# A change to a kernel

A Trainium2 kernel in raw Bass. Each change is traced through the code before it is run; then its result is given, and at the end why.

## The inputs

From the reference program:

~~~python
kernel_name = 'mk_macaron_d1_jaxref_r8_187b8b'
~~~

The reference program's inputs, by name, type and shape:

~~~text
L0_attn_x: float32 [4, 1024, 128]
L0_attn_Wq: float32 [128, 128]
L0_attn_Wk: float32 [128, 128]
L0_attn_Wv: float32 [128, 128]
L0_attn_Wo: float32 [128, 128]
L0_ffn_wqkv: float32 [2, 128, 1536]
L0_ffn_q_scale: float32 [2, 64]
L0_ffn_k_scale: float32 [2, 64]
L0_ffn_wo: float32 [2, 512, 128]
L0_ffn_ln_g: float32 [2, 128]
L0_ffn_ln_b: float32 [2, 128]
L0_ffn_w1: float32 [2, 128, 682]
L0_ffn_b1: float32 [2, 682]
L0_ffn_w2: float32 [2, 341, 128]
L0_ffn_b2: float32 [2, 128]
~~~

## The kernel

This version passes the check below. Parts that the changes do not touch are left out, as marked.

~~~python
from contextlib import ExitStack
import numpy as np
import concourse.bass as bass
from concourse import mybir
F32 = mybir.dt.float32
BF16 = mybir.dt.bfloat16
ALU = mybir.AluOpType
ACT = mybir.ActivationFunctionType
AX = mybir.AxisListType.X
P = 128
B, S = 4, 1024
NT = S // P
TOK = B * S
FH, FD = 8, 64
INNER = FH * FD
# ... lines 16 to 21 left out
CHN = [min(P, HID - P * j) for j in range(CH)]
GH, GD = 16, 8
LN_EPS = 1e-5
BLOCKS = 8
CW = TOK // BLOCKS
# ... lines 27 to 39 left out
class Count:
    def __init__(self, sem, per, by=1, first=1):
        self.sem, self.per, self.by, self.first = sem, per, by, first
    def at(self, layer, n, c):
        return (layer * NT + n) * (self.per * self.by) + (self.first + c * self.by)
def need(eng, count, layer, n, c):
    v = count.at(layer, n, c)
    if not isinstance(v, int) or v > count.first:
        eng.wait_ge(count.sem, v)
def program(nc, x, wqkv, qkscale, wo, w1, w2, cols, rope_cos, rope_sin, bandmask, identb_d, identf_d,
            gw, g_cos, g_sin, causal, stack_ones, out):
    ctx = ExitStack()
    with ctx:
        def sb(name, shape, dt=F32):
            return ctx.enter_context(nc.sbuf_tensor(name, shape, dt))
        def sem(name):
            return ctx.enter_context(nc.semaphore(name))
# ... lines 57 to 62 left out
        ones = sb("ones", [P, P])
# ... lines 64 to 66 left out
        eps = sb("eps", [P, 1])
# ... lines 68 to 80 left out
        qkn = sb("qkn", [P, 2, 2 * INNER])
        t1 = sb("t1", [P, 2, 2 * INNER])
        t2 = sb("t2", [P, 2, 2 * INNER])
# ... lines 84 to 92 left out
        h1 = sb("h1", [P, CW])
        hc = sb("hc", [P, CW])
        hq = sb("hq", [P, CW])
        rstd = sb("rstd", [P, CW])
        hn = sb("hn", [P, CW])
        gel = sb("gel", [P, CH, CW])
        act_t = sb("act_t", [P, CH, CW])
        ps = [ctx.enter_context(nc.psum_tensor(f"ps{i}", [P, 2, 512], F32)) for i in range(2)]
        psr = ctx.enter_context(nc.psum_tensor("psr", [P, 4, 512], F32))
        ps_qk, ps_s = ps
# ... lines 103 to 109 left out
        qst = [slots(t) for t in (prT[:].rearrange("p a u k -> p (a u k)"), qkn[:].rearrange("p a d -> p (a d)"),
# ... lines 111 to 113 left out
        parts = [t.bitcast(BF16)[:, 0:6 * CW].rearrange("p (a j t) -> p a j t", a=2, j=3)
                 for t in (qT[:].rearrange("p b j q -> p (b j q)"), oT[:].rearrange("p j b q -> p (j b q)"),
                           o_all[:, 0:3 * CW], o_all[:, 3 * CW:6 * CW])]
        resid = [t.rearrange("p (a t) -> p a t", a=2) for t in (sqk[:], o_all[:, 6 * CW:8 * CW])]
        y_flat, t1_flat, t2_flat = (t[:].rearrange("p a t -> p (a t)") for t in (y_in, t1, t2))
        def pT(kt, heads, lo, hi):
            n, c = S - kt * P, heads[0]
            if kt == 6:
                buf, at = y_flat, 3 * S
            elif kt == 7:
                buf, at = t2_flat, 3 * 512
            elif kt % 2 == 0:
                buf, at = y_flat, 0
            else:
                buf, at, c = (t1_flat, t2_flat)[c // 2], 0, c % 2
            return buf[:, at + c * n:at + (c + len(heads)) * n].rearrange("p (c n) -> p c n", n=n)[:, :, lo:hi]
        acc = ps_s
# ... lines 131 to 195 left out
        n_mean = sem("n_mean")
        n_cen = sem("n_cen")
        n_sq = sem("n_sq")
        n_var = sem("n_var")
        n_log = sem("n_log")
        n_rstd = sem("n_rstd")
        n_out = sem("n_out")
# ... lines 203 to 253 left out
        def steps(eng, step, layer0):
            for lay in range(layer0, layer0 + DEPTH):
                for n in range(2):
                    step((layer0, lay, n))
                with eng.Fori(2, NT - 1) as n:
# ... lines 259 to 270 left out
        def halves(m):
            return ((slice(0, 64), bass.ds(m * P, P)), (slice(64, P), bass.ds(m * P + 1, P)))
        def chunks(t):
            return t[:].rearrange("p a (c t) -> p (a c) t", t=CW)
# ... lines 275 to 307 left out
        def order(i):
# ... lines 309 to 311 left out
            for s, stream in enumerate(streams):
                at = 0.0
                for n, (cost, names) in enumerate(stream):
                    placed.append((at / whole[s] if whole[s] else n / 100, s, n, names))
                    at += cost
# ... lines 317 to 324 left out
        def max_slot(name):
            return psr[:, 2 * (RING1.index(name) % 2):2 * (RING1.index(name) % 2) + 2, :]
        def exp_slot(name):
            slot = SLOT2[RING2.index(name)]
            return ps_qk[:, slot, :] if slot < 2 else psr[:, slot - 2, :]
# ... lines 330 to 333 left out
        def max_slot_free(eng, name):
            at = RING1.index(name)
            if at >= 2:
                kind, g, *k = RING1[at - 2]
# ... lines 338 to 341 left out
        def exp_slot_free(eng, name):
            at = RING2.index(name)
            if SLOT2[at] >= 2 and GONE2[at] is None:
                eng.wait_ge(nT_sb, GROUPS)
            if GONE2[at] is not None:
                kind, g, k = RING2[GONE2[at]]
# ... lines 348 to 351 left out
        JOBS = [("v", 0), ("o2", 0), ("qkt", 0), ("qkt", 1), ("g", 0), ("g", 1), ("pt", 0), ("pt", 1), ("g", 2),
                ("v", 1), ("o2", 1), ("qkt", 2), ("qkt", 3), ("a", 0), ("a", 1), ("pt", 2), ("pt", 3), ("a", 2),
                ("v", 2), ("o2", 2), ("qkt", 4), ("qkt", 5), ("w2", 0), ("pt", 4), ("pt", 5), ("wo", 0),
                ("v", 3), ("o2", 3), ("qkt", 6), ("qkt", 7), ("mean", 0), ("pt", 6), ("pt", 7), ("var", 0), None, None]
        BANKS = 4
        FREED = {"qkt": qkt_sb, "pt": pt_sb, "o2": o2_sb, "g": gelu_done, "a": glu_done, "w2": yo_done, "wo": y1_done,
                 "mean": hc_done, "var": lnv_done}
        SLOT_LAG = {"qkt": (2, 1), "pt": (2, 2), "o2": (1, 3)}
        STEP_LAG = {"v": 0, "g": 2, "a": 2, "w2": 2, "wo": 1, "mean": 1, "var": 1}
        def bank(kind, number):
            return psr[:, JOBS.index((kind, number)) % BANKS, :]
        def bank_free(eng, cur, kind, number):
            at = JOBS.index((kind, number))
            for places in range(BANKS, 3 * len(JOBS), BANKS):
                gone, j = divmod(len(JOBS) - 1 - at + places, len(JOBS))
# ... lines 367 to 370 left out
                if kind_j in SLOT_LAG:
# ... lines 372 to 374 left out
                    done = per * ((slot - lag) % B) + half + 1
                else:
                    tile = back(cur, gone + STEP_LAG[kind_j])
                    done = number_j + 1
                if tile is not None:
                    if kind_j == "v":
                        need(eng, v_sb[number_j], *tile, 1)
                    else:
                        need(eng, FREED[kind_j], *tile, done)
# ... lines 384 to 386 left out
        def _(sp):
# ... lines 388 to 393 left out
            with sp.Fori(0, NT // 2) as i:
                for u in range(2):
                    sp.wait_ge(xt_ps, 2 * i + u + 1)
                    sp.dma_start(prT[:, u, 0:B, :], x[:, bass.ds((2 * i + u) * P, P), :].rearrange("b p d -> p b d")).then_inc(x_in[u], 16)
# ... lines 398 to 445 left out
            def store_parts(n):
# ... lines 447 to 450 left out
                heads, at = slice(b * GH, (b + 1) * GH), slice(u * CW, (u + 1) * CW)
                sp.dma_start(scratch_q[heads, :, :, at], parts[n % 4][:, 0, :, :]).then_inc(gparts_out[n % 4], 16)
                for j in range(3):
                    sp.dma_start(scratch_k[heads, j, :, at], parts[n % 4][:, 1, j, :]).then_inc(gparts_out[n % 4], 16)
            def load_ones(d):
                sp.dma_start(kst[d][9 * GD:9 * GD + 3, :, :],
                             stack_ones.unsqueeze(1).broadcast_to([3, GROUP, S])).then_inc(tail_in[d], 16)
            def load_stacks(g):
                if g >= DEEP:
                    sp.wait_ge(p2_ps, exp_count(g - DEEP, len(EXP_JOBS) - 1))
                for c in range(GROUP):
                    head = g * GROUP + c
                    q = scratch_q[head:head + 1, :, :, :].rearrange("o d j t -> (o d j) t").unsqueeze(0)
                    sp.dma_start(qst[g % DEEP][0:9 * GD, c, :], q.broadcast_to([3, 3 * GD, S])).then_inc(st_in[g % DEEP][c], 16)
                    k = scratch_k[head:head + 1, :, :, :].rearrange("o j d t -> (o j d) t").unsqueeze(1)
                    sp.dma_start(kst[g % DEEP][0:9 * GD, c, :], k.broadcast_to([3 * GD, 3, S])).then_inc(st_in[g % DEEP][c], 16)
            def store_max(g):
                sp.wait_ge(nT_sb, g + 1)
                for c in range(GROUP):
                    sp.dma_start(qst[g % DEEP][9 * GD:9 * GD + 3, c, :], nT[3 * NT * c:3 * NT * (c + 1), g % 2, :]).then_inc(nT_in[g % 2], 16)
            for b in range(B):
                need(sp, v_lo[b], DEPTH, 0, 1)
                need(sp, v_hi[b], DEPTH, 0, 0)
            for n in range(2 * B):
                store_parts(n)
                if n in (1, 3):
                    for k in (n - 1, n):
                        sp.wait_ge(gparts_out[k], 64)
                    load_ones(n // 2)
                    load_stacks(n // 2)
            for k in range(4):
                sp.wait_ge(gparts_out[k], 128)
            load_ones(2)
            load_stacks(2)
            store_max(0)
            for i in range(GROUPS):
                if 1 <= i < GROUPS - 2:
                    load_stacks(i + 2)
                if i + 1 < GROUPS:
                    store_max(i + 1)
            load_attention(DEPTH)
            load_wo(DEPTH)
            load_mlp(DEPTH)
            steps(sp, step, DEPTH)
            with sp.Fori(0, NT // 2) as i:
                for u in range(2):
                    sp.wait_ge(o_sb, 2 * i + u + 3)
                    sp.dma_start(out[:, bass.ds((2 * i + u) * P, P), :].rearrange("b p d -> p b d"), pr[:, u, 0:B, :]).then_inc(o_out[u], 16)
            for u in range(2):
                sp.wait_ge(o_out[u], 16 * (NT // 2 + 1))
        @block.tensor
        def _(pe):
            for c in credits["tensor"]:
                pe.sem_inc(c.sem, 1)
            pe.wait_ge(const_in, 96)
            pe.wait_ge(memsets, N_MEMSET)
            with pe.Fori(0, NT // 2) as i:
                for u in range(2):
                    pe.wait_ge(x_in[u], 16 * i + 16)
                    pe.wait_ge(xt_sb, 2 * i + u + 1)
                    for b in range(B):
# ... lines 512 to 525 stand in the diff
                def project_v(s):
                    bank_free(pe, cur, "v", s)
                    pe.matmul(bank("v", s), hs[:, s, :], wqkv_s[:, 2 * INNER:], start=True, stop=True).then_inc(v_ps.sem, 1)
                def project_qk(s):
                    if s == 0:
                        if isinstance(tile0[1], int) and tile0[1] == 0:
                            pe.wait_ge(wqkv_in, 16 * (tile0[0] + 1))
                        need(pe, hs_ready, *tile0, 1)
                    need(pe, qkn_done, *tile0, s)
                    for j in range(2):
                        last = pe.matmul(ps_qk[:, j, :], hs[:, s, :], wqkv_s[:, j * INNER:(j + 1) * INNER],
                                         start=True, stop=True)
                    last.then_inc(qk_ps.sem, 1)
                def turn_qk(s):
                    tile, b = item(cur, s, 1)
                    if tile is None:
                        return
                    for j in range(2):
                        need(pe, (rot_done, rotk_done)[j], *tile, b + 1)
                        bank_free(pe, cur, "qkt", 2 * s + j)
                        for i in range(PAIRS):
                            last = pe.transpose(bank("qkt", 2 * s + j)[:, i * P:(i + 1) * P],
                                                t1[:, b % 2, j * INNER + i * P:j * INNER + (i + 1) * P], identf[:])
                        last.then_inc(qkt_ps.sem, 1)
                def scores(s):
                    tile, b = item(cur, s, 1)
                    if tile is None:
                        return
                    need(pe, exp_done, *tile, b)
                    for i in range(2):
                        if i == 1:
                            need(pe, qkt_sb, *tile, 2 * b + 2)
                        pe.matmul(ps_s[:, i, :], identb[:], mask[:, bass.ds(tile[1], 1), :].broadcast_to([P, PAIRS, P]),
                                  start=True, stop=False, skip_group_check=True)
                    for j in range(PAIRS):
                        for w in range(2):
                            for i in range(2):
                                last = pe.matmul(ps_s[w * 64:(w + 1) * 64, i, j * P:(j + 1) * P],
                                                 qT[i * 64:(i + 1) * 64, b, j, w * 64:(w + 1) * 64],
                                                 kT[i * 64:(i + 1) * 64, b, j, w * WIN:w * WIN + P],
                                                 start=False, stop=(j == PAIRS - 1), skip_group_check=True)
                    last.then_inc(s_ps.sem, 1)
                def turn_probs(s):
                    tile, b = item(cur, s, 2)
                    if tile is None:
                        return
                    for h in range(2):
                        need(pe, p_norm, *tile, 2 * b + h + 1)
                        bank_free(pe, cur, "pt", 2 * s + h)
                        for i in range(4):
                            last = pe.transpose(bank("pt", 2 * s + h)[:, i * P:(i + 1) * P], pr[:, b % 2, 4 * h + i, :],
                                                identf[:])
                        last.then_inc(pt_ps.sem, 1)
                def weigh_values(s):
                    tile, b = item(cur, s, 3)
                    if tile is None:
                        return
                    need(pe, v_lo[b], *tile, 1)
                    need(pe, v_hi[b], *tile, 1)
                    bank_free(pe, cur, "o2", s)
# ... lines 586 to 626 left out
                def mean():
                    if tile1 is None:
                        return
                    need(pe, y1_done, *tile1, 1)
                    bank_free(pe, cur, "mean", 0)
                    pe.matmul(bank("mean", 0), ones[:], y_att[:, :, bass.ds(tile1[1] * P, P)], start=True, stop=True).then_inc(mean_ps.sem, 1)
                def variance():
                    if tile1 is None:
                        return
                    need(pe, hq_done, *tile1, 1)
                    bank_free(pe, cur, "var", 0)
                    pe.matmul(bank("var", 0), ones[:], hq[:], start=True, stop=True).then_inc(var_ps.sem, 1)
                for s in range(B):
# ... lines 640 to 651 left out
                    if s == 3:
                        mean()
# ... lines 654 to 663 left out
                    if s == 3:
                        variance()
# ... lines 666 to 671 left out
            pe.wait_ge(n_out, 1 + 2 * BLOCKS)
            for n in range(2 * B):
                z = y_in[:, n // 2, 1 + n % 2 * CW:1 + (n % 2 + 1) * CW]
                upto(pe, grot, 2 * n - 1)
                for j in range(2):
                    last = pe.matmul(ps_qk[:, j, :], gw_s[:, j, :], z, start=True, stop=True)
                last.then_inc(gqk_ps, 1)
                upto(pe, grot, 2 * n)
                for j in range(2):
                    last = pe.matmul(ps_s[:, j, :], gw_s[:, 2 + j, :], z, start=True, stop=True)
                last.then_inc(gqk_ps, 1)
                upto(pe, gv_sb, n - 1)
                for i in range(4):
                    last = pe.matmul(psr[:, n % 2, i * P:(i + 1) * P], z[:, i * P:(i + 1) * P], gw_s[:, 4, :],
# ... lines 686 to 717 left out
                for n, c in enumerate(heads):
                    own = where[:, n * (hi - lo):(n + 1) * (hi - lo)]
                    last = pe.matmul(own, kst[g % DEEP][0:9 * GD + 3, c, kt * P:(kt + 1) * P],
                                     qst[g % DEEP][0:9 * GD + 3, c, kt * P + lo:kt * P + hi], start=True, stop=lo > 0)
                    if lo == 0:
                        last = pe.matmul(own[:, 0:P], identb[:], causal_s[:, 1, :], start=False, stop=True)
                last.then_inc(p2_ps, 1)
            def products(g, kt, half):
                if kt == 0 and half == 0:
                    pe.wait_ge(vh_done, g + 1)
                    pe.wait_ge(zero_done, 1)
                if kt == 0:
                    upto(pe, acc_done, 2 * (g - 1) + half + 1)
                pe.wait_ge(p2_exp, exp_count(g, FIRST[kt + 1] - 1))
                lo = max(kt * P, half * 512)
                for c in range(GROUP):
                    last = pe.matmul(acc[32 * c:32 * c + VW, half, lo - half * 512:512], vh[:, g % 2, c, kt, :],
                                     pT(kt, (c,), lo - kt * P, (half + 1) * 512 - kt * P), start=(kt == 0),
                                     stop=(kt == 4 * half + 3), skip_group_check=True)
                last.then_inc(pv_ps if half else pv_lo, 1)
            def turn_products(g, half):
                exp_slot_free(pe, ("fin", g, half))
                pe.wait_ge(acc_done, 2 * g + half + 1)
                for t in range(4):
                    last = pe.transpose(exp_slot(("fin", g, half))[:, t * P:(t + 1) * P],
                                        acc_sb[:, half * 512 + t * P:half * 512 + (t + 1) * P], identf[:])
                last.then_inc(fin_ps, 1)
            for kind, g, *k in SCHEDULE:
                if kind == "max":
                    max_job(g, *k)
                if kind == "nT":
                    turn_maxima(g)
                if kind == "exp":
                    exp_job(g, *k)
                if kind == "pv":
                    products(g, *k)
                if kind == "fin":
                    turn_products(g, *k)
            with pe.Fori(0, NT // 2) as i:
                for u in range(2):
                    pe.wait_ge(w_stage, 2 * i + u + 1)
                    pe.wait_ge(w_tsb, 2 * i + u + 1)
                    for b in range(B):
                        last = pe.transpose(ps_qk[:, u, b * P:(b + 1) * P], t1[:, u, b * P:(b + 1) * P], identf[:])
                    last.then_inc(w_tps, 1)
                    pe.wait_ge(w_tsb, 2 * i + u + 3)
                    pe.wait_ge(w_done, 2 * i + u + 1)
                    pe.matmul(ps_s[:, u, :], gw_s[:, 5, :], t2[:, u, 0:CW], start=True, stop=True).then_inc(w_ps, 1)
            pe.wait_ge(w_done, NT + 2)
            norm(2, xf)
            steps(pe, step, DEPTH)
            with pe.Fori(0, NT // 2) as i:
                for u in range(2):
                    pe.wait_ge(o_stage, 2 * i + u + 1)
                    pe.wait_ge(o_sb, 2 * i + u + 1)
                    for b in range(B):
                        last = pe.transpose(ps_qk[:, u, b * P:(b + 1) * P], prT[:, u, b, :], identf[:])
                    last.then_inc(o_ps, 1)
        @block.vector
# ... lines 777 to 783 stand in the diff
            dve.memset(ones[:], 1.0 / P).then_inc(memsets, 1)
            dve.memset(eps[:], LN_EPS).then_inc(memsets, 1)
            dve.memset(tiny[:], 1e-37).then_inc(memsets, 1)
            for y in (y_in, y_att, y_mid):
                dve.memset(y[:, :, 0:1], 0.0).then_inc(memsets, 1)
            dve.memset(w2_s[:, 2, :], 0.0).then_inc(memsets, 1)
            dve.memset(hs[:], 0.0).then_inc(memsets, 1)
# ... lines 791 to 811 stand in the diff
                need(dve, qk_ps, lay, n, 0)
                if isinstance(n, int):
                    if lay % DEPTH:
                        need(dve, yo_done, lay - 1, n, 2)
                    else:
                        dve.wait_ge(n_out, 1 + BLOCKS * (2 * (lay // DEPTH) + 1))
                dve.tensor_copy(hs[:], y[:, :, bass.ds(n * P, P)]).then_inc(hs_ready.sem, 1)
            def step(cur):
                ahead, tile0, tile1, tile2 = (back(cur, d) for d in range(-1, 3))
                def sum_exponentials(s):
                    tile, b = item(cur, s, 2)
                    if tile is None:
                        return
                    need(dve, exp_done, *tile, b + 1)
                    dve.tensor_reduce(psum_e[:, b % 2, 0, :], pr[:, b % 2, :, :], axis=AX, op=ALU.add).then_inc(esum_done.sem, 1)
                def reciprocals(s):
                    tile, b = item(cur, s, 2)
                    if tile is None:
                        return
                    need(dve, esum_done, *tile, b + 1)
                    need(dve, p_norm, *tile, 2 * (b - 1))
                    dve.reciprocal(psum_e[:, b % 2, 1, :], psum_e[:, b % 2, 0, :]).then_inc(rsum_done.sem, 1)
                def keep_values(s):
                    if tile0 is None:
                        return
                    need(dve, v_ps, *tile0, s + 1)
                    need(dve, v_lo[s], *tile0, 1)
                    dve.tensor_copy(vown[:, s, :], bank("v", s)).then_inc(v_sb[s].sem, 1)
                def squares(s):
                    need(dve, sq_done, *tile0, s + 1)
                    dve.tensor_reduce(ss[:], sqk[:].rearrange("p (h d) -> p h d", d=FD), axis=AX,
                                      op=ALU.add).then_inc(ss_red.sem, 1)
                def normalise(s):
                    u = s % 2
                    need(dve, rn_done, *tile0, s + 1)
                    need(dve, t2_done, *tile0, 2 * s - 2)
                    need(dve, t1_done, *tile0, s - 1)
                    dve.scalar_tensor_tensor(out=qkn[:, u, :].rearrange("p (h d) -> p h d", d=FD),
                                             in0=rn[:].unsqueeze(2).broadcast_to([P, 2 * FH, FD]), scalar=1e12,
                                             in1=ps_qk[:].rearrange("p a (h d) -> p (a h) d", d=FD),
                                             op0=ALU.min, op1=ALU.mult).then_inc(qkn_done.sem, 1)
                def rope_cosines(s):
                    u = s % 2
                    need(dve, qkn_done, *tile0, s + 1)
                    need(dve, tab_scaled, *tile0, 2)
                    need(dve, qkt_ps, *tile0, 2 * (s - 2) + 2)
                    dve.tensor_tensor(t1[:, u, :].rearrange("p (a h d) -> p a h d", a=2, d=FD),
                                      qkn[:, u, :].rearrange("p (a h d) -> p a h d", a=2, d=FD),
                                      rope_n[:, 0, :, :].unsqueeze(2).broadcast_to([P, 2, FH, FD]),
                                      ALU.mult).then_inc(t1_done.sem, 1)
                def rope_sum(s):
                    u = s % 2
                    need(dve, t2_done, *tile0, 2 * s + 2)
                    need(dve, t1_done, *tile0, s + 1)
                    dve.tensor_tensor(t1[:, u, 0:INNER], t1[:, u, 0:INNER], t2[:, u, 0:INNER], ALU.add).then_inc(rot_done.sem, 1)
                def maxima(s):
                    tile, b = item(cur, s, 1)
                    if tile is None:
                        return
                    need(dve, s_ps, *tile, b + 1)
                    need(dve, exp_done, *tile, b - 1)
                    dve.tensor_reduce(nmax[:, b % 2, :], ps_s[:].rearrange("p a (u k) -> p (a u) k", k=P), axis=AX,
                                      op=ALU.max, negate=True).then_inc(max_done.sem, 1)
                def gated(j):
# ... lines 876 to 879 left out
                    dve.scalar_tensor_tensor(out=act_t[0:CHN[j], j, :], in0=bank("a", j)[0:CHN[j], :],
                                             scalar=cols_s[0:CHN[j], j:j + 1], in1=gel[0:CHN[j], j, :],
                                             op0=ALU.add, op1=ALU.mult).then_inc(glu_done.sem, 1)
                def layer_out():
# ... lines 884 to 888 left out
                    if lay % DEPTH == 0:
                        for rows, at in halves(m):
                            last = dve.scalar_tensor_tensor(out=y_mid[rows, :, at], in0=pv[rows], scalar=cols_s[rows, 8:9],
                                                            in1=y_att[rows, :, at], op0=ALU.add, op1=ALU.add)
# ... lines 893 to 895 left out
                    for rows, at in halves(m):
                        last = dve.scalar_tensor_tensor(out=hv[rows], in0=pv[rows], scalar=cols_s[rows, 8:9],
                                                        in1=y_att[rows, :, at], op0=ALU.add, op1=ALU.add)
                    last.then_inc(yo_done.sem, 1)
                    need(dve, yo_done, lay, m, 1)
                    xv = xT[:, :, bass.ds(m * P, P)]
                    dve.scalar_tensor_tensor(out=xv, in0=hv, scalar=0.5, in1=xv, op0=ALU.mult,
                                             op1=ALU.add).then_inc(yo_done.sem, 1)
                def attention_out():
# ... lines 905 to 909 left out
                    for rows, at in halves(m):
                        last = dve.tensor_tensor(y_att[rows, :, at], bank("wo", 0)[rows].rearrange("p (b t) -> p b t", b=B),
                                                 y[rows, :, at], ALU.add)
                    last.then_inc(y1_done.sem, 1)
                def centre():
# ... lines 915 to 919 left out
                    dve.tensor_tensor(hc[:].rearrange("p (b t) -> p b t", b=B), y_att[:, :, bass.ds(tile1[1] * P, P)],
                                      bank("mean", 0).rearrange("p (b t) -> p b t", b=B), ALU.subtract).then_inc(hc_done.sem, 1)
                def layer_norm():
# ... lines 923 to 926 left out
                    dve.tensor_tensor(hc[:], hc[:], rstd[:], ALU.mult).then_inc(hn_done.sem, 1)
# ... lines 928 to 930 left out
                    dve.tensor_scalar(hn[:], hc[:], cols_s[:, 6:7], cols_s[:, 7:8], ALU.mult,
# ... lines 932 to 973 left out
            def rotated(n, dst, src, tab, part):
                dve.wait_ge(gqk_ps, 2 * n + part + 1)
                upto(dve, gp1, n - 1)
                dve.tensor_tensor(v3(dst, n % 2), src[:], tab[:, n % 2 * CW:(n % 2 + 1) * CW].unsqueeze(1).broadcast_to([P, 2, CW]),
                                  ALU.mult).then_inc(grot, 1)
            def keep_projected_values(n):
                b, u = divmod(n, 2)
                dve.wait_ge(gv_ps, n + 1)
                dve.tensor_scalar(
                    v_all[:, b * S:(b + 1) * S].rearrange("p (h t d) -> p t h d", h=GH, t=NT)[:, 4 * u:4 * u + 4, :, :],
                    psr[:, u, :].rearrange("p (t h d) -> p t h d", t=4, d=GD), 1.0, None, ALU.mult).then_inc(gv_sb, 1)
            for n in range(2 * B + 1):
                if n < 2 * B:
                    rotated(n, t1, ps_qk, gcos, 0)
                if n > 0:
                    dve.wait_ge(gp1, n)
                    upto(dve, gp2, n - 2)
                    dve.tensor_tensor(resid[(n - 1) % 2], v3(t1, (n - 1) % 2), parts[(n - 1) % 4][:, :, 0, :],
                                      ALU.subtract).then_inc(gr1, 1)
                if n < 2 * B:
                    rotated(n, t2, ps_s, gsin, 1)
                if n > 0:
                    dve.wait_ge(gp2, n)
                    dve.tensor_tensor(parts[(n - 1) % 4][:, :, 2, :], resid[(n - 1) % 2], parts[(n - 1) % 4][:, :, 1, :],
                                      ALU.subtract).then_inc(gp3, 1)
# ... lines 999 to 1014 left out
            def split_maxima(g, op):
# ... lines 1016 to 1020 left out
                elif op == 1:
                    dve.wait_ge(n1_done, g + 1)
                    dve.tensor_tensor(nres[:], whole, part[:, :, 0, :], ALU.subtract).then_inc(r1_done, 1)
# ... lines 1024 to 1026 left out
                else:
                    dve.wait_ge(n2_done, g + 1)
                    dve.tensor_tensor(part[:, :, 2, :], nres[:], part[:, :, 1, :], ALU.subtract).then_inc(n3_done, 1)
            def keep_turned(g):
                dve.wait_ge(nT_ps, g + 1)
                if g >= 2:
                    dve.wait_ge(nT_in[g % 2], 64 * (g // 2))
                dve.tensor_copy(nT[:, g % 2, :], max_slot(("nT", g))[0:GROUP * 3 * NT, 0, 0:P // 2].bitcast(BF16)).then_inc(nT_sb, 1)
            def finish(g, half):
                where = exp_slot(("fin", g, half)).rearrange("p (t c w) -> p t c w", c=GROUP, w=32)
                dve.wait_ge(fin_ps, 2 * g + half + 1)
                upto(dve, o_done, 2 * g + half - 1)
                dve.reciprocal(orec[:, half, :, :], where[:, :, :, GD]).then_inc(orec_done, 1)
                dve.wait_ge(orec_done, 2 * g + half + 1)
                dve.tensor_tensor(
                    o_all[:, g * GROUP * NT * GD:(g + 1) * GROUP * NT * GD].rearrange("p (c t d) -> p t c d", c=GROUP, d=GD)[:, 4 * half:4 * half + 4, :, :],
                    where[:, :, :, 0:GD], orec[:, half, :, :].unsqueeze(3).broadcast_to([P, NT // 2, GROUP, GD]),
                    ALU.mult).then_inc(o_done, 1)
            for kind, g, *k in SCHEDULE:
                if kind == "max":
                    maxima_of(g, *k)
                if kind == "split":
                    split_maxima(g, *k)
                if kind == "nT":
                    keep_turned(g)
                if kind == "fin":
                    finish(g, *k)
            with dve.Fori(0, NT // 2) as i:
                for u in range(2):
                    dve.wait_ge(w_tps, 2 * i + u + 1)
                    dve.wait_ge(o_done, 2 * GROUPS)
                    dve.tensor_scalar(t1[:, u, 0:CW].rearrange("p (b h d) -> p b h d", b=B, d=GD),
                                      o_all.rearrange("p (b h t d) -> p b h t d", b=B, h=GH, d=GD)[:, :, :, bass.ds(2 * i + u, 1), :].rearrange("p b h o d -> p b h (o d)"),
                                      1.0, None, ALU.mult).then_inc(w_stage, 1)
                for u in range(2):
                    dve.wait_ge(w_ps, 2 * i + u + 1)
                    xv = xT[:, :, bass.ds((2 * i + u) * P, P)]
                    dve.tensor_tensor(xv, xv, ps_s[:, u, :].rearrange("p (b t) -> p b t", b=B), ALU.add).then_inc(w_done, 1)
            dve.wait_ge(w_done, NT + 2)
            for y in (y_in, y_att, y_mid):
                dve.memset(y[:, :, 0:1], 0.0).then_inc(zero_done, 1)
            dve.wait_ge(zero_done, 4)
            norm(2, xf, y_in, True)
            stage(DEPTH, 0)
            steps(dve, step, DEPTH)
            with dve.Fori(0, NT // 2) as i:
                for u in range(2):
                    dve.wait_ge(o_ps, 2 * i + u + 1)
                    dve.tensor_scalar(prT[:, u, 0:B, :], xT[:, :, bass.ds((2 * i + u) * P, P)], 1.0, None, ALU.mult).then_inc(o_stage, 1)
        @block.scalar
        def _(act):
            for c in credits["scalar"]:
                act.sem_inc(c.sem, 1)
            act.sem_inc(xt_sb, 2)
            act.sem_inc(o_sb, 2)
            act.wait_ge(memsets, N_MEMSET)
            with act.Fori(0, NT // 2) as i:
                for u in range(2):
                    act.wait_ge(xt_ps, 2 * i + u + 3)
# ... lines 1086 to 1103 stand in the diff
                    if tile0 is None:
                        return
                    need(act, v_ps, *tile0, s + 1)
                    need(act, v_lo[s], *tile0, 1)
                    act.activation(vown[:, s, :], bank("v", s), ACT.Copy).then_inc(v_sb[s].sem, 1)
                def keep_outputs(s):
                    tile, b = item(cur, s, 3)
                    if tile is None:
                        return
                    need(act, wo_ps, *tile, 0)
                    need(act, o2_ps, *tile, b + 1)
                    act.activation(oT[:, :, b, :], bank("o2", s).rearrange("p (j q) -> p j q", j=PAIRS),
                                   ACT.Copy).then_inc(o2_sb.sem, 1)
                def squares(s):
                    if tile0 is None:
                        return
                    need(act, qk_ps, *tile0, s + 1)
                    need(act, ss_red, *tile0, s)
                    act.activation(sqk[:], ps_qk[:].rearrange("p a c -> p (a c)"), ACT.Square).then_inc(sq_done.sem, 1)
                def inverse_norms(s):
                    if tile0 is None:
                        return
                    need(act, ss_red, *tile0, s + 1)
                    act.activation(lnss[:], ss[:], ACT.Ln, bias=tiny[:]).then_inc(rn_log.sem, 1)
                    need(act, rn_log, *tile0, s + 1)
                    act.activation(rn[:], lnss[:], ACT.Exp, scale=-0.5).then_inc(rn_done.sem, 1)
                def keep_qk(s):
                    tile, b = item(cur, s, 1)
                    if tile is None:
                        return
                    need(act, qkt_ps, *tile, 2 * b + 1)
                    act.activation(qT[:, b, :, :], bank("qkt", 2 * s).rearrange("p (j q) -> p j q", j=PAIRS),
                                   ACT.Copy).then_inc(qkt_sb.sem, 1)
                    need(act, qkt_ps, *tile, 2 * b + 2)
                    need(act, k_carry, *tile, b + 1)
                    act.activation(kT[:, b, :, WIN:WIN + P], bank("qkt", 2 * s + 1).rearrange("p (j t) -> p j t", j=PAIRS),
                                   ACT.Copy).then_inc(qkt_sb.sem, 1)
                def keep_probs(s):
                    tile, b = item(cur, s, 2)
                    if tile is None:
                        return
                    need(act, o2_ps, *tile, b - 1)
                    for h in range(2):
                        need(act, pt_ps, *tile, 2 * b + h + 1)
                        act.activation(prT[:, b % 2, 4 * h:4 * h + 4, :].rearrange("p u q -> p (u q)"),
                                       bank("pt", 2 * s + h), ACT.Copy).then_inc(pt_sb.sem, 1)
                def exponentials(s):
                    tile, b = item(cur, s, 1)
                    if tile is None:
                        return
                    u = b % 2
                    need(act, max_done, *tile, b + 1)
                    need(act, pt_ps, *tile, 2 * (b - 2) + 2)
                    for j in range(UNITS):
                        last = act.activation(pr[:, u, j, :], ps_s[:, j // 4, (j % 4) * P:(j % 4 + 1) * P], ACT.Exp,
                                              bias=nmax[:, u, j:j + 1])
                    last.then_inc(exp_done.sem, 1)
                def gelu(j):
                    if tile2 is None:
                        return
                    need(act, g_ps, *tile2, j + 1)
                    act.activation(gel[0:CHN[j], j, :], bank("g", j)[0:CHN[j], :], ACT.Gelu,
                                   bias=cols_s[0:CHN[j], 3 + j:4 + j]).then_inc(gelu_done.sem, 1)
                def square_centred():
# ... lines 1168 to 1170 left out
                    act.activation(hq[:], hc[:], ACT.Square).then_inc(hq_done.sem, 1)
                def deviation():
# ... lines 1173 to 1175 left out
                    act.activation(hq[:], bank("var", 0), ACT.Ln, bias=eps[:]).then_inc(lnv_done.sem, 1)
                    need(act, lnv_done, *tile1, 1)
                    act.activation(rstd[:], hq[:], ACT.Exp, scale=-0.5).then_inc(rstd_done.sem, 1)
# ... lines 1179 to 1206 left out
            for n in range(2 * B + 1):
# ... lines 1208 to 1210 left out
                if n < 2 * B:
# ... lines 1212 to 1214 left out
                    act.activation(parts[n % 4][:, :, 0, :], v3(t1, n % 2), ACT.Copy).then_inc(gp1, 1)
            act.wait_ge(gp3, 2 * B)
            def exponentials_of(g, k):
# ... lines 1218 to 1223 left out
                act.activation(pT(kt, heads, lo, hi), exp_slot(("exp", g, k))[:, 0:len(heads) * (hi - lo)].rearrange("p (c n) -> p c n", c=len(heads)),
                               ACT.Exp, scale=float(GD) ** -0.5).then_inc(p2_exp, 1)
# ... lines 1226 to 1237 left out
            with act.Fori(0, NT // 2) as i:
                for u in range(2):
                    act.wait_ge(w_tps, 2 * i + u + 3)
                    act.activation(t2[:, u, 0:CW], ps_qk[:, u, :], ACT.Copy).then_inc(w_tsb, 1)
# ... lines 1242 to 1244 left out
            with act.Fori(0, NT // 2) as i:
                for u in range(2):
                    act.wait_ge(o_ps, 2 * i + u + 3)
                    act.wait_ge(o_out[u], 16 * i + 16)
                    act.activation(pr[:, u, 0:B, :].rearrange("p b t -> p (b t)"), ps_qk[:, u, :], ACT.Copy).then_inc(o_sb, 1)
        @block.gpsimd
        def _(pool):
            for c in credits["gpsimd"]:
                pool.sem_inc(c.sem, 1)
            pool.sem_inc(xt_ps, 2)
            pool.sem_inc(o_ps, 2)
            for c in (w_tps, w_tsb, w_done):
                pool.sem_inc(c, 2)
            for u in range(2):
                pool.sem_inc(o_out[u], 16)
            def scale_tables(lay, n):
# ... lines 1261 to 1263 left out
                for i, tab in enumerate((ropec, ropes)):
                    pool.tensor_tensor(rope_n[:, i, :, :], tab[:, bass.ds(n, 1), :, :].rearrange("p o a d -> p (o a) d"),
                                       scl[:, i, :, :], ALU.mult).then_inc(tab_scaled.sem, 1)
            def step(cur):
                def carry_keys(tile, b):
                    pool.tensor_copy(kT[:, b, :, 0:WIN], kT[:, b, :, P:P + WIN]).then_inc(k_carry.sem, 1)
                for s in range(B):
# ... lines 1271 to 1273 left out
                    if tile is not None:
                        need(pool, rsum_done, *tile, b + 1)
                        for h in range(2):
                            half = pr[:, b % 2, 4 * h:4 * h + 4, :]
                            pool.tensor_tensor(half, half, psum_e[:, b % 2, 1, 4 * h:4 * h + 4].unsqueeze(2).broadcast_to([P, 4, P]),
                                               ALU.mult).then_inc(p_norm.sem, 1)
                    tile = back(cur, 0)
                    if tile is not None:
# ... lines 1282 to 1285 left out
                        for a in range(2):
                            src = qkn[:, u, :].rearrange("p (a h d) -> p a h d", a=2, d=FD)[:, :, :, (1 - a) * 32:(2 - a) * 32]
                            dst = t2[:, u, :].rearrange("p (a h d) -> p a h d", a=2, d=FD)[:, :, :, a * 32:(a + 1) * 32]
                            tab = rope_n[:, 1, :, a * 32:(a + 1) * 32].unsqueeze(2).broadcast_to([P, 2, FH, 32])
                            pool.tensor_tensor(dst, src, tab, ALU.mult).then_inc(t2_done.sem, 1)
# ... lines 1291 to 1294 left out
                        pool.tensor_tensor(t1[:, u, INNER:], t1[:, u, INNER:], t2[:, u, INNER:], ALU.add).then_inc(rotk_done.sem, 1)
                        carry_keys(tile, s)
            steps(pool, step, 0)
            for n in range(2 * B):
                pool.wait_ge(grot, 2 * n + 2)
                pool.tensor_tensor(t1[:, n % 2, :], t1[:, n % 2, :], t2[:, n % 2, :], ALU.add).then_inc(gsum, 1)
# ... lines 1301 to 1313 left out
def rope_tables():
# ... lines 1315 to 1320 left out
    scale = (base[None, :] ** power[:, None]).astype(np.float32)
    cos, sin = np.cos(freqs), np.sin(freqs)
    both = lambda a, b: np.stack([np.concatenate([a * scale * 8.0, b * scale * 8.0], 1),
                                  np.concatenate([a / scale, b / scale], 1)], 1)
# ... lines 1325 to 1339 left out
def kernel(L0_attn_x, L0_attn_Wq, L0_attn_Wk, L0_attn_Wv, L0_attn_Wo, L0_ffn_wqkv, L0_ffn_q_scale, L0_ffn_k_scale,
# ... lines 1341 to 1366 left out
    arrays["stack_ones"] = np.ones((3, S), ml_dtypes.bfloat16)
# ... lines 1368 to 1373 left out
~~~

## The check

Each version is built for the chip and then run in the instruction-level simulator with its race detector on. The run must end, and the outputs must be finite and agree with the reference within bounds. A version can fail by a data race, a semaphore race, a deadlock, NaN or inf, wrong values, a read of memory that it has not written, or a refusal by the build. The simulator fills memory that was never written with NaN and refuses most reads of bytes that still belong to an earlier tile.

## Change 1, to the kernel above

~~~diff
--- before.py
+++ after.py
@@ -512,14 +512,22 @@
                         last = pe.transpose(ps_qk[:, u, b * P:(b + 1) * P], prT[:, u, b, :], identf[:])
                     last.then_inc(xt_ps, 1)
             def norm(k, src):
-                with pe.Fori(0, BLOCKS // 4) as i:
-                    for u in range(4):
-                        pe.wait_ge(n_cen, 1 + k * BLOCKS + 4 * i)
-                        pe.matmul((ps_qk, ps_s)[u // 2][:, u % 2, :], ones[:], src[:, bass.ds((4 * i + u) * CW, CW)],
-                                  start=True, stop=True).then_inc(n_mean, 1)
-                    for u in range(4):
-                        pe.wait_ge(n_sq, k * BLOCKS + 4 * i + u + 1)
-                        pe.matmul(psr[:, u, :], ones[:], chunks(t1)[:, u, :], start=True, stop=True).then_inc(n_var, 1)
+                def mean(c):
+                    if c >= 4:
+                        pe.wait_ge(n_cen, k * BLOCKS + c - 3)
+                    pe.matmul((ps_qk, ps_s)[c % 4 // 2][:, c % 2, :], ones[:], src[:, c * CW:(c + 1) * CW],
+                              start=True, stop=True).then_inc(n_mean, 1)
+                def variance(c):
+                    pe.wait_ge(n_sq, k * BLOCKS + c + 1)
+                    if c >= 4:
+                        pe.wait_ge(n_log, k * BLOCKS + c - 3)
+                    pe.matmul(psr[:, c % 4, :], ones[:], chunks(t1)[:, c % 4, :], start=True, stop=True).then_inc(n_var, 1)
+                for c in range(4):
+                    mean(c)
+                for c in range(BLOCKS):
+                    variance(c)
+                    if c + 4 < BLOCKS:
+                        mean(c + 4)
             xf = xT[:, :, :].rearrange("p b t -> p (b t)")
             def step(cur):
                 tile0, tile1, tile2 = (back(cur, d) for d in range(3))
@@ -777,7 +785,6 @@
         def _(dve):
             for c in credits["vector"]:
                 dve.sem_inc(c.sem, 1)
-            dve.sem_inc(n_cen, 1)
             dve.sem_inc(n_out, 1)
             for buf in (kT[:], vown[:], vprev[:]):
                 dve.memset(buf, 0.0).then_inc(memsets, 1)
@@ -791,21 +798,26 @@
             dve.wait_ge(memsets, N_MEMSET)
             dve.wait_ge(const_in, 96)
             def norm(k, src, dst, skewed):
-                done = 1 + k * BLOCKS
-                with dve.Fori(0, BLOCKS // 4) as i:
-                    for u in range(4):
-                        dve.wait_ge(n_mean, k * BLOCKS + 4 * i + u + 1)
-                        dve.wait_ge(n_out, done + 4 * i)
-                        dve.tensor_tensor(chunks(qkn)[:, u, :], src[:, bass.ds((4 * i + u) * CW, CW)],
-                                          (ps_qk, ps_s)[u // 2][:, u % 2, :], ALU.subtract).then_inc(n_cen, 1)
-                    for u in range(4):
-                        dve.wait_ge(n_rstd, k * BLOCKS + 4 * i + u + 1)
-                        dve.wait_ge(n_cen, done + 4 * i + u + 1)
-                        for rows, at in ((slice(0, 64), 0), (slice(64, P), 1)) if skewed else ((slice(0, P), 1),):
-                            last = dve.tensor_tensor(
-                                dst[rows, bass.ds(2 * i + u // 2, 1), at + (u % 2) * CW:at + (u % 2 + 1) * CW].rearrange("p a t -> p (a t)"),
-                                chunks(qkn)[rows, u, :], chunks(t2)[rows, u, :], ALU.mult)
-                        last.then_inc(n_out, 1)
+                def centred(c):
+                    dve.wait_ge(n_mean, k * BLOCKS + c + 1)
+                    if c >= 4:
+                        dve.wait_ge(n_out, 1 + k * BLOCKS + c - 3)
+                    dve.tensor_tensor(chunks(qkn)[:, c % 4, :], src[:, c * CW:(c + 1) * CW],
+                                      (ps_qk, ps_s)[c % 4 // 2][:, c % 2, :], ALU.subtract).then_inc(n_cen, 1)
+                def scaled(c):
+                    dve.wait_ge(n_rstd, k * BLOCKS + c + 1)
+                    dve.wait_ge(n_cen, k * BLOCKS + c + 1)
+                    for rows, at in ((slice(0, 64), 0), (slice(64, P), 1)) if skewed else ((slice(0, P), 1),):
+                        at += c % 2 * CW
+                        last = dve.tensor_tensor(dst[rows, c // 2, at:at + CW], chunks(qkn)[rows, c % 4, :],
+                                                 chunks(t2)[rows, c % 4, :], ALU.mult)
+                    last.then_inc(n_out, 1)
+                for c in range(4):
+                    centred(c)
+                for c in range(BLOCKS):
+                    scaled(c)
+                    if 1 <= c and c + 3 < BLOCKS:
+                        centred(c + 3)
             def stage(lay, n):
                 y = (y_in, y_mid)[lay % DEPTH]
                 dve.wait_ge(v_ps.sem, v_ps.at(lay, n, 0))
@@ -1086,18 +1098,22 @@
                     act.activation(xT[:, :, bass.ds((2 * i + u) * P, P)], ps_qk[:, u, :].rearrange("p (b t) -> p b t", b=B),
                                    ACT.Copy).then_inc(xt_sb, 1)
             def norm(k):
-                done = 1 + k * BLOCKS
-                with act.Fori(0, BLOCKS // 4) as i:
-                    for u in range(4):
-                        act.wait_ge(n_cen, done + 4 * i + u + 1)
-                        act.activation(chunks(t1)[:, u, :], chunks(qkn)[:, u, :], ACT.Square).then_inc(n_sq, 1)
-                    for u in range(4):
-                        act.wait_ge(n_var, k * BLOCKS + 4 * i + u + 1)
-                        act.wait_ge(n_out, done + 4 * i)
-                        act.activation(chunks(t2)[:, u, :], psr[:, u, :], ACT.Ln, bias=eps[:]).then_inc(n_log, 1)
-                    for u in range(4):
-                        act.wait_ge(n_log, k * BLOCKS + 4 * i + u + 1)
-                        act.activation(chunks(t2)[:, u, :], chunks(t2)[:, u, :], ACT.Exp, scale=-0.5).then_inc(n_rstd, 1)
+                def squared(c):
+                    act.wait_ge(n_cen, k * BLOCKS + c + 1)
+                    act.activation(chunks(t1)[:, c % 4, :], chunks(qkn)[:, c % 4, :], ACT.Square).then_inc(n_sq, 1)
+                def inverted(c):
+                    act.wait_ge(n_var, k * BLOCKS + c + 1)
+                    if c >= 4:
+                        act.wait_ge(n_out, 1 + k * BLOCKS + c - 3)
+                    act.activation(chunks(t2)[:, c % 4, :], psr[:, c % 4, :], ACT.Ln, bias=eps[:]).then_inc(n_log, 1)
+                    act.wait_ge(n_log, k * BLOCKS + c + 1)
+                    act.activation(chunks(t2)[:, c % 4, :], chunks(t2)[:, c % 4, :], ACT.Exp, scale=-0.5).then_inc(n_rstd, 1)
+                for c in range(4):
+                    squared(c)
+                for c in range(BLOCKS):
+                    inverted(c)
+                    if 1 <= c and c + 3 < BLOCKS:
+                        squared(c + 3)
             def step(cur):
                 tile0, tile1, tile2 = (back(cur, d) for d in range(3))
                 def keep_values(s):
~~~

### Trace

1. The diff, hunk by hunk.
   - PE `norm`: the two-trip `Fori` becomes static `mean(c)` and `variance(c)` for c = 0..7. It touches the four banks of `ps_qk`/`ps_s`, `psr` banks 0..3, the `t1` chunks, `n_mean`, `n_cen`, `n_sq`, `n_var`, and a new wait on `n_log`.
   - DVE start: `dve.sem_inc(n_cen, 1)` is removed; `dve.sem_inc(n_out, 1)` stays.
   - DVE `norm`: becomes `centred(c)` and `scaled(c)`, with `qkn` slot c % 4, `t2` slot c % 4, `dst[rows, c // 2, at:at + CW]`, `n_mean`, `n_out`, `n_cen`, `n_rstd`.
   - ACT `norm`: becomes `squared(c)` and `inverted(c)`, with `t1`, `t2`, `psr`, `n_cen`, `n_sq`, `n_var`, `n_out`, `n_log`, `n_rstd`.

2. Do the `n_cen` values fit once the bias is gone? Each norm gives eight increments, so before norm k the value is 8k, and after `centred(c)` it is 8k + c + 1. `scaled(c)` and `squared(c)` wait for exactly 8k + c + 1. `mean(c)` for c >= 4 waits for 8k + c - 3, which is `centred(c-4)`. For k = 1, c = 4 that is 9, the first increment of that norm. No other printed line waits on `n_cen`, so the counts agree.

3. Does `n_out` keep its bias consistently? It begins at 1, and `scaled(c)` brings it to 1 + 8k + c + 1. The waits for c >= 4 ask 1 + 8k + c - 3, which is `scaled(c-4)`. At c = 4, k = 0 this is 2; at c = 7 it is 5. The outside waits keep their meaning: `stage` asks 9 for layer 0 and 25 for layer DEPTH, and PE asks 17 before the projections.

4. Order on PE: m0 m1 m2 m3, v0, m4, v1, m5, v2, m6, v3, m7, v4, v5, v6, v7. On DVE: c0..c3, s0, s1, c4, s2, c5, s3, c6, s4, c7, s5, s6, s7. On ACT: q0..q3, i0, i1, q4, i2, q5, i3, q6, i4, q7, i5, i6, i7. Every helper runs once for each of eight blocks on every engine; the guards `1 <= c and c + 3 < BLOCKS` yield 4, 5, 6, 7.

5. Can these three orders block each other? First trip: m0..m3 have no wait inside `norm`, c0..c3 follow `n_mean` 1..4, q0..q3 follow, v0 follows q0, i0 follows v0, s0 follows i0. Likewise v1, i1, s1: between v0 and v1 stands m4, needing `n_cen` 1, already there. Then c4 needs m4 and s0; both are behind it.
   Middle: i2 stands after q4, which needs c4, and c4 precedes s2 on DVE, so s2's wait for i2 does not hold c4 back. c5 needs m5, which follows v1, and s1. i3 needs q5, hence c5, which precedes s3. i4 follows q6, hence c6, which precedes s4; it also needs v4, which follows m7, whose `n_cen` 4 is old.
   Last: q7 needs c7, which stands after s4, and s4 needs i4, which stands before q7. s5 needs i5 after q7, and c7 is already issued. v5..v7 need q5..q7 and `n_log` 2..4. No cycle exists.

6. Are the mean banks protected? m4 rewrites bank 0 of `ps_qk` after `n_cen` 1, c0's read complete. m7 waits for 4, so bank 1 of `ps_s` is free. While c1 reads bank 1, m4 writes bank 0; the Trainium skill's PSUM page places collisions per bank and quadrant, so separate banks are clean.

7. Are the `psr` banks protected? v4 waits for `n_log` 1, the Ln read of bank 0. v7 waits for 4. The later Exp touches only `t2`. ACT reading bank 1 beside v4 in bank 0 is again separate banks.

8. `qkn` slots: c4 overwrites slot 0. Its readers are q0 and s0. s0 is covered by `n_out` 2. q0 is covered by q0 → `n_sq` 1 → v0 → `n_var` 1 → i0 → `n_rstd` 1 → s0. For c7 the same chain runs through block 3. s4 reads what c4 wrote and waits for `n_cen` 5, a completion semaphore, so the same-engine read on the Vector engine is fenced.

9. `t1` slots: q4 overwrites slot 0, which v0 reads. i0 already waited for `n_var` 1 on ACT before q4. For q7, slot 3, i3 waited for `n_var` 4. Before v4 reads slot 0 it waits for `n_sq` 5. Closed.

10. `t2` slots: i4 writes slot 0 after `n_out` 2, so s0 has read it. Exp waits for `n_log` c + 1, so the in-place read is of landed data. s4 waits for `n_rstd` 5. The two-part skewed scale increments only on its second instruction; the Trainium skill's PSUM page says VectorE's queue is strict FIFO, so the first part precedes it.

11. What did the removed first-trip waits guard at k >= 1? They asked for the whole of the previous norm. Norm 0 is followed by `stage`, whose wait for 9 precedes `hs_ready`, which PE needs for every layer; norm 1's last scale is covered by PE's wait for 17, and ACT and DVE later depend on PE's `gqk_ps`. Before norm 2, PE and DVE wait for `w_done` NT + 2, which implies the `ps_s` reads, and through `w_tsb` the `ps_qk` reads. ACT's t2 writes at k = 2 follow `n_var`, behind DVE's post-`w_done` centring. The calls of norms 0 and 1 stand in left-out lines; the removed waits asked for 1 and 9 there: 1 is the starting increment alone, and 9 is covered by the wait of `stage` and the `hs_ready` behind it, so they ordered nothing extra.

12. Addresses: `CW` is 512, `c * CW` ends at 4096, the width of `xf`. Output c = 7, upper rows: batch 3, columns 513..1024, the same place as `2 * i + u // 2` and `(u % 2) * CW` gave. `at += c % 2 * CW` acts on a fresh loop value. Input and output rows begin together at 0 or 64, so the quadrant rule for two SBUF inputs holds. Plain slices replace register offsets on the same tensors; no dtype or engine changes.

13. Semaphore races: each of the seven semaphores is still raised by one engine only, in its program order, so no wait can be met by a foreign increment. The new `n_log` wait on PE reads ACT's increments only.

14. Weighing: the riskiest new access is c4 over `qkn` slot 0 while blocks 1..3 are in flight. It is closed by `dve.wait_ge(n_out, 1 + k * BLOCKS + c - 3)` with the chain of step 8. The next, v4 over `psr` bank 0, is closed by the new `n_log` wait. No count, slot or order fails in the printed lines, so the version is expected to pass.

Verdict before the run: it passes the check (chance of passing: 93 in 100).

### Result

The version passed the check.

## Why change 1 passed

A near version failed with a data race:

~~~text
RaceCondition: Single-core race (core 0)
WRITE(qkn) without proper synchronization with prior op READ(qkn) which is DVE instruction #16, but this WRITE is only synchronized with DVE instructions through #15.
Prior Instruction I-11607 : DVE TensorTensor wait:S[n_cen]>=1 out=[dt.float32@y_in_set:[[4100, 64], [1, 512]]] in=[dt.float32@qkn_set:[[2048, 64], [1, 512]], dt.float32@t2_set:[[2048, 64], [1, 512]]] op=AluOpType.mult 
Current Instruction I-11610 : DVE TensorTensor wait:S[n_mean]>=5 out=[dt.float32@qkn_set:[[2048, 128], [1, 512]]] in=[dt.float32@xT_set+2048:[[4096, 128], [1, 512]], dt.float32@ps0_set:[[1024, 128], [1, 512]]] op=AluOpType.subtract  update:S[n_cen]++1
~~~

From that version to this one:

~~~diff
--- before.py
+++ after.py
@@ -801,4 +801,6 @@
                 def centred(c):
                     dve.wait_ge(n_mean, k * BLOCKS + c + 1)
+                    if c >= 4:
+                        dve.wait_ge(n_out, 1 + k * BLOCKS + c - 3)
                     dve.tensor_tensor(chunks(qkn)[:, c % 4, :], src[:, c * CW:(c + 1) * CW],
                                       (ps_qk, ps_s)[c % 4 // 2][:, c % 2, :], ALU.subtract).then_inc(n_cen, 1)
@@ -815,6 +817,6 @@
                 for c in range(BLOCKS):
                     scaled(c)
-                    if c + 4 < BLOCKS:
-                        centred(c + 4)
+                    if 1 <= c and c + 3 < BLOCKS:
+                        centred(c + 3)
             def stage(lay, n):
                 y = (y_in, y_mid)[lay % DEPTH]
@@ -1107,9 +1109,10 @@
                     act.wait_ge(n_log, k * BLOCKS + c + 1)
                     act.activation(chunks(t2)[:, c % 4, :], chunks(t2)[:, c % 4, :], ACT.Exp, scale=-0.5).then_inc(n_rstd, 1)
-                for c in range(BLOCKS + 3):
-                    if c < BLOCKS:
-                        squared(c)
-                    if c >= 3:
-                        inverted(c - 3)
+                for c in range(4):
+                    squared(c)
+                for c in range(BLOCKS):
+                    inverted(c)
+                    if 1 <= c and c + 3 < BLOCKS:
+                        squared(c + 3)
             def step(cur):
                 tile0, tile1, tile2 = (back(cur, d) for d in range(3))
~~~

The easiest place to break is the reuse of `qkn` slot 0. `centred(4)` writes the chunk that `scaled(0)` reads on the same engine. Inside `centred`, `dve.wait_ge(n_out, 1 + k * BLOCKS + c - 3)` asks for 2 at k = 0, c = 4. The starting 1 plus the increment of `scaled(0)` meets it.

The near version has no such wait and calls `centred(c + 4)` straight after `scaled(c)`. Its message names that pair. I-11607 multiplies 64 rows of `qkn` and `t2` chunk 0 into `y_in`, with no update printed, so it is the first half of `scaled(0)`. I-11610 subtracts with `n_mean` >= 5 and `xT_set+2048`, which is 4 * 512, so it is `centred(4)`. Waiting on `n_mean` 5 reaches back through `mean(4)` to `n_cen` 1, a point before `scaled(0)`.

The rule, taken from the message, is that queue order on the Vector engine does not order a later write against an earlier read; a wait or an explicit drain must. The wait supplies this order. Moving the call to `centred(c + 3)` puts `scaled(1)` between the two; that move alone brings no wait on `scaled(0)`, likely only slack (not run).

On a chip. No chip run of this version is shown, and a pass in the simulator leaves that open.

The trace in hindsight. The forecast was right. Step 8 decided it: it paired `centred(4)` with `scaled(0)` through `n_out` 2, and the square of block 0 through `n_sq`, `n_var` and `n_rstd`. The near version's message confirms that this pair needs a wait. Recounted: `n_out` 2 to 5 for c = 4 to 7, `n_cen` 9 for k = 1, c = 4, and 25 in `stage` for layer DEPTH all hold.

Step 11 rests partly on left-out calls of norms 0 and 1. The pass settles that doubt, and the deadlock doubt of step 5, for the checker only. Step 10 relies on the queue's order for the unsignalled first half; the pass shows that the checker accepts the second half's increment as covering it.

To carry over. When a batched loop over slots becomes a rolling one, find for each rewritten slot its last reader, even one on the same Vector queue, and check that a semaphore wait before the rewrite, or for a reader on the same queue an explicit drain, covers that reader.
